# Reordering the VectorE schedule of the gating and slot-numbering pipeline in the third layer's per-tile loop

A Trainium2 kernel in raw Bass, reviewed for correctness before it was run.

## The reference

~~~python
import numpy as np
import jax
import jax.numpy as jnp
def _softmax(x, axis=-1):
    return jax.nn.softmax(x, axis=axis)
def _gelu(x):
    return jax.nn.gelu(x, approximate=True)
def _silu(x):
    return jax.nn.silu(x)
def _sigmoid(x):
    return jax.nn.sigmoid(x)
def _layernorm(x, axis=-1, eps=1e-05):
    m = jnp.mean(x, axis=axis, keepdims=True)
    v = jnp.var(x, axis=axis, keepdims=True)
    return (x - m) / jnp.sqrt(v + eps)
def _scatter_add(tgt, idx, src, axis=0):
    return tgt.at[idx].add(src)
def _segment_sum(src, seg, n):
    return jax.ops.segment_sum(src, seg, n)
kernel_name = 'mk_gnn_ffn_d2_gnn_r8_456778'
def setup_inputs(seed: int=0):
    np.random.seed(seed)
    _w = jnp.asarray
    def _rec_inputs():
        import jax
        import jax.numpy as jnp
        _gk = jax.random.key(seed)
        x = -0.0003713 + 1 * jax.random.normal(jax.random.fold_in(_gk, 1), (12500, 256), jnp.float32)
        _s = jax.random.randint(jax.random.fold_in(_gk, 2), (100000,), 0, 12500, jnp.int32)
        _d = jax.random.randint(jax.random.fold_in(_gk, 3), (100000,), 0, 12500, jnp.int32)
        _loop = jnp.arange(12500, dtype=jnp.int32)
        src = jnp.concatenate([_s, _d, _loop])
        dst = jnp.concatenate([_d, _s, _loop])
        _o = jnp.argsort(dst, stable=True)
        src = src[_o]
        dst = dst[_o]
        edge_type_8 = jax.random.randint(jax.random.fold_in(_gk, 13), (212500,), 0, 8, jnp.int32)
        edge_weight = jax.random.uniform(jax.random.fold_in(_gk, 14), (212500,), jnp.float32, 0.0, 1)
        return (x, src, dst, edge_type_8, edge_weight)
    x, src, dst, edge_type_8, edge_weight = _rec_inputs()
    def _L0_gnn_setup():
        import jax, jax.numpy as jnp
        import numpy as np
        N_NODES = 6250
        N_EDGES = 100000
        IN_FEAT = 256
        OUT_FEAT = 256
        NUM_RELS = 8
        NUM_BASES = 8
        SUBMAT_IN = IN_FEAT // NUM_BASES
        SUBMAT_OUT = OUT_FEAT // NUM_BASES
        key = jax.random.key(seed)
        k_h, k_w, k_src, k_dst, k_rel, k_norm = jax.random.split(key, 6)
        h = jax.random.normal(k_h, (N_NODES, IN_FEAT), dtype=jnp.float32)
        weight = jax.random.normal(k_w, (NUM_RELS, NUM_BASES * SUBMAT_IN * SUBMAT_OUT), dtype=jnp.float32) * 0.05
        edge_src = jax.random.randint(k_src, (N_EDGES,), 0, N_NODES, dtype=jnp.int32)
        edge_dst = jax.random.randint(k_dst, (N_EDGES,), 0, N_NODES, dtype=jnp.int32)
        edge_rel = jax.random.randint(k_rel, (N_EDGES,), 0, NUM_RELS, dtype=jnp.int32)
        edge_norm = jax.random.uniform(k_norm, (N_EDGES,), dtype=jnp.float32)
        return {'h': h, 'weight': weight, 'edge_src': edge_src, 'edge_dst': edge_dst, 'edge_rel': edge_rel, 'edge_norm': edge_norm}
    _L0_gnn_all = _L0_gnn_setup()
    _L0_gnn_in = {k: v for k, v in _L0_gnn_all.items() if k in ('weight',)}
    del _L0_gnn_all
    def _L0_ffn_setup():
        import jax, jax.numpy as jnp
        import numpy as np
        B, S, D = (8, 512, 256)
        H = 4 * D
        CAPACITY = 0.5
        key = jax.random.key(seed)
        ks = jax.random.split(key, 6)
        x = jax.random.normal(ks[0], (B, S, D), dtype=jnp.float32)
        attention_mask = jnp.zeros((B, 1, 1, S), dtype=jnp.float32)
        wr = jax.random.normal(ks[1], (D, 1), dtype=jnp.float32) * 0.02
        br = jnp.zeros((1,), dtype=jnp.float32)
        w1 = jax.random.normal(ks[2], (D, H), dtype=jnp.float32) * 0.02
        b1 = jnp.zeros((H,), dtype=jnp.float32)
        w2 = jax.random.normal(ks[3], (H, D), dtype=jnp.float32) * 0.02
        b2 = jnp.zeros((D,), dtype=jnp.float32)
        return {'x': x, 'attention_mask': attention_mask, 'wr': wr, 'br': br, 'w1': w1, 'b1': b1, 'w2': w2, 'b2': b2}
    _L0_ffn_all = _L0_ffn_setup()
    _L0_ffn_in = {k: v for k, v in _L0_ffn_all.items() if k in ('attention_mask', 'wr', 'br', 'w1', 'b1', 'w2', 'b2')}
    del _L0_ffn_all
    def _L1_gnn_setup():
        import jax, jax.numpy as jnp
        import numpy as np
        N = 12500
        E = 200000
        IN = 256
        H = 4
        C = 64
        key = jax.random.key(seed)
        k1, k2, k3, k4, k5, k6 = jax.random.split(key, 6)
        x = jax.random.normal(k1, (N, IN), dtype=jnp.float32)
        edge_index = jax.random.randint(k2, (2, E), 0, N, dtype=jnp.int64)
        W = jax.random.normal(k3, (IN, H * C), dtype=jnp.float32) * (1.0 / np.sqrt(IN))
        att_src = jax.random.normal(k4, (H, C), dtype=jnp.float32) * 0.1
        att_dst = jax.random.normal(k5, (H, C), dtype=jnp.float32) * 0.1
        bias = jax.random.normal(k6, (H * C,), dtype=jnp.float32) * 0.01
        return {'x': x, 'edge_index': edge_index, 'W': W, 'att_src': att_src, 'att_dst': att_dst, 'bias': bias}
    _L1_gnn_all = _L1_gnn_setup()
    _L1_gnn_in = {k: v for k, v in _L1_gnn_all.items() if k in ('W', 'att_src', 'att_dst', 'bias')}
    del _L1_gnn_all
    def _L1_ffn_setup():
        import jax, jax.numpy as jnp
        import numpy as np
        B, S, D, E, H, K = (4, 512, 256, 8, 512, 2)
        key = jax.random.key(seed)
        ks = jax.random.split(key, 6)
        x = jax.random.normal(ks[0], (B, S, D), jnp.float32)
        Wg = jax.random.normal(ks[1], (D, E), jnp.float32) * 0.02
        bg = jnp.zeros((E,), jnp.float32)
        W1 = jax.random.normal(ks[2], (E, D, H), jnp.float32) * 0.02
        b1 = jnp.zeros((E, H), jnp.float32)
        W2 = jax.random.normal(ks[3], (E, H, D), jnp.float32) * 0.02
        b2 = jnp.zeros((E, D), jnp.float32)
        return {'x': x, 'Wg': Wg, 'bg': bg, 'W1': W1, 'b1': b1, 'W2': W2, 'b2': b2}
    _L1_ffn_all = _L1_ffn_setup()
    _L1_ffn_in = {k: v for k, v in _L1_ffn_all.items() if k in ('Wg', 'bg', 'W1', 'b1', 'W2', 'b2')}
    del _L1_ffn_all
    return {'x': x, 'src': src, 'dst': dst, 'edge_type_8': edge_type_8, 'edge_weight': edge_weight, 'L0_gnn_weight': _L0_gnn_in['weight'], 'L0_ffn_attention_mask': _L0_ffn_in['attention_mask'], 'L0_ffn_wr': _L0_ffn_in['wr'], 'L0_ffn_br': _L0_ffn_in['br'], 'L0_ffn_w1': _L0_ffn_in['w1'], 'L0_ffn_b1': _L0_ffn_in['b1'], 'L0_ffn_w2': _L0_ffn_in['w2'], 'L0_ffn_b2': _L0_ffn_in['b2'], 'L1_gnn_W': _L1_gnn_in['W'], 'L1_gnn_att_src': _L1_gnn_in['att_src'], 'L1_gnn_att_dst': _L1_gnn_in['att_dst'], 'L1_gnn_bias': _L1_gnn_in['bias'], 'L1_ffn_Wg': _L1_ffn_in['Wg'], 'L1_ffn_bg': _L1_ffn_in['bg'], 'L1_ffn_W1': _L1_ffn_in['W1'], 'L1_ffn_b1': _L1_ffn_in['b1'], 'L1_ffn_W2': _L1_ffn_in['W2'], 'L1_ffn_b2': _L1_ffn_in['b2']}
def reference(x, src, dst, edge_type_8, edge_weight, L0_gnn_weight, L0_ffn_attention_mask, L0_ffn_wr, L0_ffn_br, L0_ffn_w1, L0_ffn_b1, L0_ffn_w2, L0_ffn_b2, L1_gnn_W, L1_gnn_att_src, L1_gnn_att_dst, L1_gnn_bias, L1_ffn_Wg, L1_ffn_bg, L1_ffn_W1, L1_ffn_b1, L1_ffn_W2, L1_ffn_b2):
    import jax
    import jax.numpy as jnp
    def _L0_gnn_ref(h, weight, edge_src, edge_dst, edge_rel, edge_norm):
        import jax, jax.numpy as jnp
        import numpy as np
        N_NODES = 6250
        N_EDGES = 100000
        IN_FEAT = 256
        OUT_FEAT = 256
        NUM_RELS = 8
        NUM_BASES = 8
        SUBMAT_IN = IN_FEAT // NUM_BASES
        SUBMAT_OUT = OUT_FEAT // NUM_BASES
        N, in_feat = h.shape
        R = weight.shape[0]
        msg = h[edge_src] * edge_norm[:, None]
        seg = edge_rel * N + edge_dst
        agg = jax.ops.segment_sum(msg, seg, num_segments=R * N)
        agg = agg.reshape(R, N, NUM_BASES, SUBMAT_IN)
        W = weight.reshape(R, NUM_BASES, SUBMAT_IN, SUBMAT_OUT)
        out = jnp.einsum('rnbi,rbio->nbo', agg, W)
        return out.reshape(N, NUM_BASES * SUBMAT_OUT)
    def _L0_ffn_ref(x, attention_mask, wr, br, w1, b1, w2, b2):
        import jax, jax.numpy as jnp
        import numpy as np
        B, S, D = (8, 512, 256)
        H = 4 * D
        CAPACITY = 0.5
        b, s, d = x.shape
        weights = (jnp.einsum('bsd,do->bso', x, wr) + br)[..., 0]
        k = max(1, int(CAPACITY * s))
        kk = k - 1 if k > 1 else 1
        _, idx = jax.lax.top_k(weights, k)
        sel_idx = idx[:, :kk]
        sel = jnp.take_along_axis(x, sel_idx[:, :, None], axis=1)
        h = jax.nn.gelu(jnp.einsum('bkd,dh->bkh', sel, w1) + b1)
        y = jnp.einsum('bkh,hd->bkd', h, w2) + b2
        w_sel = jnp.take_along_axis(weights, sel_idx, axis=1)
        y = y * w_sel[..., None]
        batch_idx = jnp.arange(b)[:, None]
        processed = jnp.zeros_like(x).at[batch_idx, sel_idx].set(y)
        return processed + x
    def _L1_gnn_ref(x, edge_index, W, att_src, att_dst, bias):
        import jax, jax.numpy as jnp
        import numpy as np
        N = 12500
        E = 200000
        IN = 256
        H = 4
        C = 64
        n = x.shape[0]
        loops = jnp.arange(n, dtype=edge_index.dtype)
        src = jnp.concatenate([edge_index[0], loops])
        dst = jnp.concatenate([edge_index[1], loops])
        xp = (x @ W).reshape(n, H, C)
        a_src = jnp.einsum('nhc,hc->nh', xp, att_src)
        a_dst = jnp.einsum('nhc,hc->nh', xp, att_dst)
        alpha = jax.nn.leaky_relu(a_src[src] + a_dst[dst], negative_slope=0.2)
        amax = jax.ops.segment_max(alpha, dst, num_segments=n)
        amax = jnp.where(jnp.isfinite(amax), amax, 0.0)
        ex = jnp.exp(alpha - amax[dst])
        denom = jax.ops.segment_sum(ex, dst, num_segments=n)
        w = ex / denom[dst]
        msg = xp[src] * w[..., None]
        agg = jax.ops.segment_sum(msg, dst, num_segments=n)
        out = agg.reshape(n, H * C) + bias
        return jax.nn.elu(out)
    def _L1_ffn_ref(x, Wg, bg, W1, b1, W2, b2):
        import jax, jax.numpy as jnp
        import numpy as np
        B, S, D, E, H, K = (4, 512, 256, 8, 512, 2)
        Bv, Sv, Dv = x.shape
        gate_scores = x @ Wg + bg
        _, idx = jax.lax.top_k(gate_scores, K)
        mask = jax.nn.one_hot(idx, E, dtype=x.dtype).sum(axis=-2)
        xf = x.reshape(-1, Dv)
        mf = mask.reshape(-1, E)
        h = jax.nn.gelu(jnp.einsum('td,edh->teh', xf, W1) + b1[None], approximate=False)
        y = jnp.einsum('teh,ehd->ted', h, W2) + b2[None]
        out = jnp.einsum('ted,te->td', y, mf)
        return out.reshape(Bv, Sv, Dv)
    edge_index = jnp.stack([src, dst])
    x = x + _L0_gnn_ref(_layernorm(x, axis=-1), L0_gnn_weight, src, dst, edge_type_8, edge_weight)
    x = x + _L0_ffn_ref(_layernorm(x, axis=-1)[None], L0_ffn_attention_mask, L0_ffn_wr, L0_ffn_br, L0_ffn_w1, L0_ffn_b1, L0_ffn_w2, L0_ffn_b2)[0]
    x = x + _L1_gnn_ref(_layernorm(x, axis=-1), edge_index, L1_gnn_W, L1_gnn_att_src, L1_gnn_att_dst, L1_gnn_bias)
    x = x + _L1_ffn_ref(_layernorm(x, axis=-1)[None], L1_ffn_Wg, L1_ffn_bg, L1_ffn_W1, L1_ffn_b1, L1_ffn_W2, L1_ffn_b2)[0]
    return x
_drawn_inputs = setup_inputs
def setup_inputs(seed=0):
    import zlib
    import numpy as np
    out = dict(_drawn_inputs(seed))
    spreads = {'L0_ffn_b1': (0.0, 0.8),
     'L0_ffn_b2': (0.0, 0.646),
     'L1_ffn_bg': (0.0, 0.1),
     'L1_ffn_b1': (0.0, 0.491),
     'L1_ffn_b2': (0.0, 0.1)}
    factors = {'L0_ffn_wr': 3.734,
     'L0_ffn_w1': 4.25,
     'L0_ffn_w2': 3.976,
     'L1_gnn_bias': 8.0,
     'L1_gnn_att_dst': 3.38}
    for name, (base, spread) in spreads.items():
        noise = np.random.default_rng([zlib.crc32(name.encode()), seed]).standard_normal(out[name].shape)
        drawn = base * np.exp(spread * noise) if base else spread * noise
        out[name] = jnp.asarray(drawn.astype(out[name].dtype))
    for name, factor in factors.items():
        out[name] = (out[name] * factor).astype(out[name].dtype)
    return out
~~~

## The kernel before

This version passed the check below.

Parts that the change does not touch are left out, as marked.

~~~python
from contextlib import ExitStack
import concourse.bass as bass
from concourse import mybir
F32 = mybir.dt.float32
I32 = mybir.dt.int32
ALU = mybir.AluOpType
ACT = mybir.ActivationFunctionType
AX = mybir.AxisListType
ds = bass.ds
P = 128
N = 12500
E = 212500
D = 256
HALVES = D // P
R = 8
NB, SB = 8, 32
H0 = 1024
KEEP = 12500 // 2 - 1
HEADS, CH = 4, 64
X, H1 = 8, 512
NT = -(-N // P)
NP = NT * P
ROW = -(-(-(-E // P)) // P) * P
CHUNKS = ROW
SPAN = 2
WIDE = SPAN * P
SPANS = CHUNKS // SPAN
ACC = NP + WIDE
KR = ROW // P
EPS = 1e-5
BIG = 1e30
U = 16
GRP = 4
ITER = CHUNKS // U
SELS = 4
PICKS = 8
PAIRS = NT // 2
CAP = NP + P
TILES = 2 * NT + X
RING = 7
# ... lines 41 to 49 left out
def wait_past(eng, semaphore, n):
    if not isinstance(n, int) or n > 0:
        eng.wait_ge(semaphore, n)
def gnn_kernel(nc, a, out):
    ctx = ExitStack()
    def dram(name, shape, dt=F32):
        return nc.dram_tensor(name, shape, dt, kind="Internal").ap()
# ... lines 57 to 65 left out
    with ctx:
        in_use = []
        def sem(name):
            in_use.append(nc.alloc_semaphore(name=name))
# ... lines 70 to 74 left out
        def at(stack, name, shape, dt=F32):
            return stack.enter_context(nc.sbuf_tensor(name, shape, dt))
        def bank(stack, name, *shape, banks=1):
            t = stack.enter_context(nc.psum_tensor(name, [P, 512 * banks], F32))
# ... lines 79 to 81 left out
            view = t[:, 0:size]
            return view.rearrange("p (a b) -> p a b", a=shape[0]) if len(shape) == 2 else view
        ident = at(ctx, "ident", [P, P])
        iota_i = at(ctx, "iota_i", [P, WIDE], I32)
# ... lines 86 to 108 left out
        with ExitStack() as st:
# ... lines 110 to 128 left out
            with nc.Block() as block:
# ... lines 130 to 190 left out
                def _(pe):
# ... lines 192 to 196 left out
                    def step(t, i, b, left):
                        pe.wait_ge(hT_ready, t + 1)
                        for k in range(HALVES):
# ... lines 200 to 202 left out
                            for c in range(R * P // 512):
                                mm = pe.matmul(psO[k][:, c * 512:(c + 1) * 512], hT[:, b, k, :],
                                               rel_w[:, k, c * 512:(c + 1) * 512], start=True, stop=True)
                            mm.then_inc(product[k], 1)
                    pe.wait_ge(w_in, 16)
# ... lines 208 to 210 left out
        def aggregate(name, table, sums, index, local, first, scale, per_head):
            with ExitStack() as st:
                rows = at(st, f"{name}_rows", [P, U, D])
                staged = at(st, f"{name}_staged", [P, U], I32)
                pick = at(st, f"{name}_pick", [P, PICKS, WIDE])
                apart = at(st, f"{name}_apart", [P, PICKS, WIDE]) if per_head else None
                scaled = at(st, f"{name}_scaled", [P, PICKS, D]) if per_head else None
                part = [bank(st, f"{name}_part{k}", HALVES, 512, banks=HALVES)[:, :, 0:WIDE] for k in range(SELS)]
                idx_taken, idx_ready, idx_seen = sem(f"{name}_idx_taken"), sem(f"{name}_idx_ready"), sem(f"{name}_idx_seen")
# ... lines 220 to 222 left out
                product, added, cleared = sem(f"{name}_product"), sem(f"{name}_added"), sem(f"{name}_cleared")
                rows_used, used_from = (rows_scaled, 0) if per_head else (product, 1)
                GROUPS = U // GRP
                with nc.Block() as block:
                    @block.scalar
                    def _(act):
                        def matrices(n, half, first_pass=False):
                            if not first_pass:
                                act.wait_ge(product, n * GRP - GRP + 1)
                            act.sem_inc(apart_go, 1)
# ... lines 233 to 241 left out
                        if per_head:
                            matrices(0, 0, True)
                            matrices(1, 1, True)
                        with act.Fori(1, ITER) as i:
                            for g in range(GROUPS):
# ... lines 247 to 258 left out
                    def _(pool):
                        def gathers(i, g, first_pass):
                            if not first_pass:
                                pool.wait_ge(rows_used, U * i - U + (g + 1) * GRP + used_from)
                            pool.wait_ge(idx_ready, GROUPS * i + g + 1)
# ... lines 264 to 269 left out
                        for g in range(GROUPS):
                            gathers(0, g, True)
                        with pool.Fori(1, ITER) as i:
                            for g in range(GROUPS):
                                gathers(i, g, False)
                    @block.tensor
                    def _(pe):
                        pe.sem_inc(product, 1)
                        with pe.Fori(0, ITER) as i:
                            for s in range(U):
                                c = i * U + s
                                if per_head:
                                    pe.wait_ge(rows_scaled, c + 1)
                                    pe.wait_ge(picked, i * GROUPS + s // GRP + 1)
                                else:
                                    pe.wait_ge(gathered[s], 16 * i + 16)
                                    pe.wait_ge(picked, c + 1)
                                if s % SPAN == 0:
                                    pe.wait_ge(added, i * (U // SPAN) + s // SPAN + 1)
                                for k in range(HALVES):
                                    left = scaled[:, s % PICKS, k * P:(k + 1) * P] if per_head else rows[:, s, k * P:(k + 1) * P]
                                    mm = pe.matmul(part[s // SPAN % SELS][:, k, :], left, pick[:, s % PICKS, :],
                                                   start=(s % SPAN == 0), stop=(s % SPAN == SPAN - 1))
                                mm.then_inc(product, 1)
                    @block.vector
                    def _(v):
# ... lines 296 to 312 left out
                        v.sem_inc(added, 3)
                        if not per_head:
                            matrix(0, 0)
                            matrix(1, 1)
                        v.wait_ge(cleared, 2)
                        with v.Fori(0, ITER) as i:
                            for s in range(0, U, 2 * SPAN):
                                d, w = i * (U // SPAN) + s // SPAN, s // SPAN
                                for j in range(2 * SPAN):
                                    if per_head:
                                        scaling(i, s + j)
                                    else:
                                        matrix(i * U + s + j + 2, (s + j + 2) % U)
                                both = v.value_load(first[0:1, ds(i * (U // SPAN // 2) + w // 2, 1)], min_val=0, max_val=2 ** 31 - 1)
# ... lines 327 to 530 left out
        with ExitStack() as st:
# ... lines 532 to 551 left out
            OPS = 9
            with nc.Block() as block:
# ... lines 554 to 565 left out
                def _(pe):
                    with pe.Fori(0, 33) as i:
                        pe.wait_ge(counted, i + 1)
                        pe.matmul(psC, ones[:, :], count[:, :], start=True, stop=True).then_inc(total, 1)
                    pe.wait_ge(counted, 34)
                    pe.wait_ge(tri, 1)
                    pe.matmul(psU, upto[:, :], same[:, :], start=True, stop=True)
                    pe.matmul(psA, ones[:, :], same[:, :], start=True, stop=True).then_inc(total, 1)
                @block.vector
                def _(v):
# ... lines 576 to 629 left out
        with ExitStack() as st:
            EXT = D + 2 * HEADS
# ... lines 632 to 749 left out
        CHANS = 2 * HEADS + 1 + HEADS
        share = at(chans, "share", [P, CHUNKS, HEADS])
        chan = at(chans, "chan", [P, CHANS, ROW])
        SRC, DST, LOOP, TOP = 0, HEADS, 2 * HEADS, 2 * HEADS + 1
        source = at(chans, "s6_source", [P, ROW], I32)
        with ExitStack() as st:
# ... lines 756 to 762 left out
            with nc.Block() as block:
# ... lines 764 to 795 left out
                def _(pool):
                    def gathers(i, g, first_pass):
                        if not first_pass:
                            pool.wait_ge(kept, U // GRP * i - U // GRP + g + 1)
                        pool.wait_ge(idx_ready, U // GRP * i + g + 1)
# ... lines 801 to 806 left out
                    for g in range(U // GRP):
                        gathers(0, g, True)
                    with pool.Fori(1, ITER) as i:
                        for g in range(U // GRP):
                            gathers(i, g, False)
        end_stage()
        with ExitStack() as st:
# ... lines 814 to 823 left out
            MAXES = HEADS + 1 + HEADS
# ... lines 825 to 836 left out
            TURNS = (MAXES, MAXES, HEADS, HEADS)
            with nc.Block() as block:
# ... lines 839 to 870 left out
                def _(v):
# ... lines 872 to 876 left out
                    def exchange(e, values, largest):
                        n, back = TURNS[e], e % 2
                        order = slice(None, None, -1 if back else 1)
                        then(v.tensor_copy(border[:, 1, 0:n], whole[:, back:back + 1].broadcast_to([P, n])))
                        v.tensor_copy(border[:, 0, 0:n], values).then_inc(border_ready, 1)
                        v.wait_ge(border_turned, e + 1)
                        then(v.tensor_copy(rowwise[0:n, 0, :], psB[0][0:n, :]))
                        if largest:
                            then(v.tensor_scalar(rowwise[0:n, 1, :], psB[1][0:n, :], 1.0, BIG, ALU.subtract, ALU.mult))
                        else:
                            then(v.tensor_copy(rowwise[0:n, 1, :], psB[1][0:n, :]))
                        none = -BIG if largest else 0.0
                        outside = slice(P, P + 1) if back else slice(0, 1)
                        inside = slice(0, P) if back else slice(1, P + 1)
                        then(v.memset(carry[0:n, outside], none))
                        v.tensor_tensor_scan(carry[0:n, inside][:, order], rowwise[0:n, 1, order], rowwise[0:n, 0, order], none,
                                             ALU.add if largest else ALU.mult, ALU.max if largest else ALU.add).then_inc(carry_ready, 1)
                        v.wait_ge(carry_turned, e + 1)
                        then(v.tensor_copy(start[:, 0:n], psS[:, 0:n]))
# ... lines 896 to 925 left out
                    for c in range(HEADS + 1):
                        then(v.tensor_tensor_scan(chan[:, DST + c, :], cut[:, :], chan[:, DST + c, :], -BIG, ALU.add, ALU.max))
                    exchange(0, chan[:, DST:DST + MAXES, ROW - 1:ROW].rearrange("p c o -> p (c o)"), True)
                    for c in range(MAXES):
                        then(v.tensor_tensor_scan(chan[:, DST + c, :], cut[:, :], chan[:, DST + c, :], start[:, c:c + 1], ALU.add, ALU.max))
                    to_all(1, DST, MAXES)
                    scores, dst_logits, tops = (chan[:, c:c + HEADS, :] for c in (SRC, DST, TOP))
                    for each in (scores, tops):
                        then(v.tensor_tensor(each, each, dst_logits, ALU.add))
                        for c in range(HEADS):
                            one = each[:, c, :]
                            then(v.scalar_tensor_tensor(out=one, in0=one, scalar=0.2, in1=one, op0=ALU.mult, op1=ALU.max))
                    v.tensor_tensor(scores, scores, tops, ALU.subtract).then_inc(scores_ready, 1)
                    v.wait_ge(scores_ready, 1)
# ... lines 940 to 962 left out
        with ExitStack() as st:
# ... lines 964 to 971 left out
            with nc.Block() as block:
# ... lines 973 to 981 left out
                def _(v):
                    v.wait_ge(edges_in, 16 * 5)
                    pair_up(v, first, alone, edges_ready)
                    v.tensor_tensor(local[:, :].rearrange("p (d j) -> p d j", j=SPAN),
                                    first_all[:, :].unsqueeze(2).broadcast_to([P, SPANS, SPAN]),
                                    ends[:, :].rearrange("p (d j) -> p d j", j=SPAN), ALU.subtract).then_inc(edges_ready, 1)
            aggregate("s8", xp_table, sums, index, local, first, share, True)
        end_stage()
        w1_b1 = at(ctx, "exp_w1_b1", [P, X, HALVES * H1 + H1 // P])
# ... lines 991 to 1001 left out
        with ExitStack() as st:
# ... lines 1003 to 1044 left out
            with nc.Block() as block:
# ... lines 1046 to 1067 left out
                def _(pool):
                    def step(t, i, b, left):
# ... lines 1070 to 1072 left out
                        pool.tensor_tensor(rstd[:, b, :], ve[:, b, :], neg_half[:, :], ALU.pow).then_inc(rstd_step, 1)
                        if not isinstance(t, int) or t > 1:
                            order(t - 2, b)
                        if not isinstance(t, int) or t > 4:
                            scatter(t - 5, 1 - b)
                    def order(t, b):
# ... lines 1079 to 1102 left out
                def _(act):
# ... lines 1104 to 1112 left out
                    def step(t, i, b, left):
# ... lines 1114 to 1117 left out
                            exp_below(t + 1, 1 - b)
                        act.wait_ge(turned, t + 1)
                        wait_past(act, scored, t - 1)
                        act.activation(hT[:, b, :, :], psH[b], ACT.Copy).then_inc(hT_ready, 1)
                        act.wait_ge(normed, t + 1)
                        act.wait_ge(held, t + 1)
                        act.sem_inc(kept_go, 1)
                        act.activation(sums[:, :, ds(t * P, P)], h[:, b, :].rearrange("p (k c) -> p k c", k=HALVES), ACT.Copy).then_inc(kept, 1)
                        if not isinstance(t, int) or t > 3:
                            move(t - 4, i - 2, b)
                    def move(t, i, b):
                        act.wait_ge(kept, t + 1)
                        act.wait_ge(placed, t + 1)
                        wait_past(act, scattered[b], 32 * i)
                        act.sem_inc(kept_go, 1)
                        act.activation(staged[:, b, :], slots[:, ds(t, 1), :].rearrange("p o j -> p (o j)"), ACT.Copy).then_inc(moved_done, 1)
                        act.activation(moved[:, b, :].rearrange("p (k c) -> p k c", k=HALVES), sums[:, :, ds(t * P, P)], ACT.Copy).then_inc(moved_done, 1)
                    hold(0, 0)
                    hold(1, 1)
                    exp_below(0, 0)
                    by_tiles(act, step, peel=3)
                    for t in range(NT - 4, NT):
                        move(t, t // 2, t % 2)
                @block.tensor
                def _(pe):
                    def unturn(t, b):
                        pe.wait_ge(held, t + 1)
                        for k in range(HALVES):
                            mm = pe.transpose(psX[b][:, k * P:(k + 1) * P], fixed[:, b, k, :], ident[:, :])
                        mm.then_inc(unturned, 1)
                    def number(t, b):
                        pe.wait_ge(masked, t + 1)
                        pe.matmul(psC[b][:, 0:X], upto[:, :], mask[:, b, :], start=True, stop=True)
                        pe.matmul(psC[b][:, X:2 * X], ones[:, :], mask[:, b, :], start=True, stop=True).then_inc(counted, 1)
                    def step(t, i, b, left):
                        if left == 2:
                            pe.wait_ge(z_done, t + 1)
                            unturn(t + 2, b)
                        pe.wait_ge(normed, t + 1)
                        wait_past(pe, hT_ready, t - 1)
                        for k in range(HALVES):
                            mm = pe.transpose(psH[b][:, k, :], h[:, b, k * P:(k + 1) * P], ident[:, :])
                        mm.then_inc(turned, 1)
                        pe.wait_ge(hT_ready, t + 1)
                        wait_past(pe, gated, t - 1)
                        for k in range(HALVES):
                            mm = pe.matmul(psR[b], hT[:, b, k, :], wg[:, k, :], start=(k == 0), stop=(k == HALVES - 1))
                        mm.then_inc(scored, 1)
                        if not isinstance(t, int) or t > 1:
                            number(t - 2, b)
                    unturn(0, 0)
                    unturn(1, 1)
                    pe.wait_ge(w_in, 48)
                    pe.wait_ge(const_i, 3)
                    by_tiles(pe, step, peel=3)
                    number(NT - 2, NT % 2)
                    number(NT - 1, (NT - 1) % 2)
                @block.vector
                def _(v):
                    def total(t, i, b):
                        v.wait_ge(unturned, t + 1)
                        v.tensor_tensor(z[:, b, :], psX[b], bias[:, :], ALU.add).then_inc(z_done, 1)
                    def positive(t, i, b):
                        v.wait_ge(x_in[b], 16 * i + 16)
                        v.wait_ge(z_done, t + 1)
                        v.scalar_tensor_tensor(out=part[:, b, :], in0=z[:, b, :], scalar=0.0, in1=x2[:, b, :],
                                               op0=ALU.max, op1=ALU.add).then_inc(part_done, 1)
                    def residual(t, i, b):
                        v.wait_ge(exp_done, t + 1)
                        v.wait_ge(part_done, t + 1)
                        wait_past(v, x3_out[b], 16 * i)
                        v.scalar_tensor_tensor(out=x3[:, b, :], in0=below[:, b, :], scalar=-1.0, in1=part[:, b, :],
                                               op0=ALU.add, op1=ALU.add).then_inc(x3_done, 1)
                    def stats(t, b):
                        v.wait_ge(x3_done, t + 1)
                        v.bn_stats(stat[:, b, :], x3[:, b, :]).then_inc(stats_done, 1)
                    def moment(t, b):
                        v.wait_ge(stats_done, t + 1)
                        v.sem_inc(stats_seen, 1)
                        v.bn_aggr(mv[:, b, :], stat[:, b, :]).then_inc(moments, 1)
                    def normalise(t, b):
                        v.wait_ge(rstd_step, 2 * t + 2)
                        wait_past(v, turned, t - 1)
                        wait_past(v, kept, t - 1)
                        v.tensor_scalar(h[:, b, :], x3[:, b, :], mv[:, b, 0:1], rstd[:, b, :],
                                        ALU.subtract, ALU.mult).then_inc(normed, 1)
                    def score(t, b):
                        v.wait_ge(scored, t + 1)
                        v.tensor_tensor(gate[:, b, :], psR[b], bg[:, :], ALU.add).then_inc(gated, 1)
                    def compare(t, b):
                        v.wait_ge(gated, t + 1)
                        other = gate[:, b, :].unsqueeze(1).broadcast_to([P, X, X])
                        own = gate[:, b, :].unsqueeze(2).broadcast_to([P, X, X])
                        v.tensor_tensor(ties[:, b, :, :], other, own, ALU.is_equal).then_inc(compared, 1)
                        v.tensor_tensor(wins[:, b, :, :], other, own, ALU.is_gt).then_inc(compared, 1)
                    def choose(t, b):
                        v.wait_ge(ordered, 2 * t + 2)
                        v.sem_inc(rank_go, 1)
                        v.tensor_reduce(rank[:, b, :], wins[:, b, :, :], AX.X, ALU.add).then_inc(ranked, 1)
                    def mark(t, b):
                        v.wait_ge(ranked, t + 1)
                        v.tensor_scalar(mask[:, b, :], rank[:, b, :], 2.0, None, ALU.is_lt).then_inc(masked, 1)
                        v.tensor_scalar(mask_all[:, ds(t, 1), :].rearrange("p o x -> p (o x)"), rank[:, b, :], 2.0, None, ALU.is_lt)
                    def assign(t, b):
                        v.wait_ge(counted, t + 1)
                        if not isinstance(t, int) or t > 0:
                            v.wait_ge(place_step, 5 * t)
                        v.tensor_tensor(place[:, b, :], psC[b][:, 0:X], count[:, :], ALU.add).then_inc(place_step, 1)
                    def count_on(t, b):
                        v.wait_ge(place_step, 5 * t + 1)
                        v.tensor_tensor(count[:, :], count[:, :], psC[b][:, X:2 * X], ALU.add).then_inc(place_step, 1)
                        v.tensor_copy(place_all[:, ds(t, 1), :].rearrange("p o x -> p (o x)"), place[:, b, :]).then_inc(place_step, 1)
                    def of_chosen(t, b):
                        v.wait_ge(place_step, 5 * t + 3)
                        v.tensor_tensor(place[:, b, :], place[:, b, :], mask[:, b, :], ALU.mult).then_inc(place_step, 1)
                    def two_places(t, b):
                        v.wait_ge(place_step, 5 * t + 4)
                        v.tensor_reduce(both[:, b, :], place[:, b, :], AX.X, ALU.add)
                        v.tensor_reduce(second[:, b, :], place[:, b, :], AX.X, ALU.max).then_inc(place_step, 1)
                    def note(t, b):
                        v.wait_ge(place_step, 5 * t + 5)
                        v.sem_inc(noted_go, 1)
                        v.tensor_copy(slots[:, ds(t, 1), 1], second[:, b, :])
                        v.tensor_tensor(slots[:, ds(t, 1), 0], both[:, b, :], second[:, b, :], ALU.subtract).then_inc(placed, 1)
                    def step(t, i, b, left):
                        one, two, three = (True, True, True) if not isinstance(t, int) else (t > 0, t > 1, t > 2)
                        if left:
                            total(t + 1, i + b, 1 - b)
                        if three:
                            assign(t - 3, 1 - b)
                        if left:
                            positive(t + 1, i + b, 1 - b)
                        if three:
                            count_on(t - 3, 1 - b)
                        normalise(t, b)
                        if three:
                            of_chosen(t - 3, 1 - b)
                        if two:
                            choose(t - 2, b)
                        if one:
                            score(t - 1, 1 - b)
                        if left:
                            residual(t + 1, i + b, 1 - b)
                        if two:
                            mark(t - 2, b)
                        if three:
                            two_places(t - 3, 1 - b)
                        if one:
                            compare(t - 1, 1 - b)
                        if left:
                            stats(t + 1, 1 - b)
                        if three:
                            note(t - 3, 1 - b)
                        if left:
                            moment(t + 1, 1 - b)
                    def last_places(t):
                        b = t % 2
                        assign(t, b)
                        count_on(t, b)
                        of_chosen(t, b)
                        two_places(t, b)
                        note(t, b)
                    v.wait_ge(const_i, 3)
                    v.tensor_scalar(lower[:, :, :], lower_i[:, :, :], 0.5, None, ALU.is_gt).then_inc(const, 1)
                    v.tensor_copy(base[:, :], base_i[:, :]).then_inc(const, 1)
                    v.tensor_copy(count[:, :], base_i[:, :]).then_inc(const, 1)
                    v.wait_ge(const, 3)
                    v.wait_ge(w_in, 48)
                    total(0, 0, 0)
                    positive(0, 0, 0)
                    residual(0, 0, 0)
                    stats(0, 0)
                    moment(0, 0)
                    by_tiles(v, step, peel=3)
                    score(NT - 1, (NT - 1) % 2)
                    compare(NT - 1, (NT - 1) % 2)
                    last_places(NT - 3)
                    for t in range(NT - 2, NT):
                        choose(t, t % 2)
                        mark(t, t % 2)
                        last_places(t)
        with ExitStack() as st:
            zeros = at(st, "s10_zeros", [P, D])
            line_i = at(st, "s10_line_i", [P, 1], I32)
            line = at(st, "s10_line", [P, 1])
            tile_i = at(st, "s10_tile_i", [1, TILES], I32)
            fill = at(st, "s10_fill", [P, X], I32)
            many_i = at(st, "s10_many_i", [P, X], I32)
            many = at(st, "s10_many", [P, X])
            end = at(st, "s10_end", [P, X])
            shift = at(st, "s10_shift", [P, X])
            both = at(st, "s10_both", [P, NT])
            second = at(st, "s10_second", [P, NT])
            over = at(st, "s10_over", [1, TILES, X])
            exp_f = at(st, "s10_exp_f", [1, TILES])
            begin = at(st, "s10_begin", [1, TILES])
            made10, zero_made, filled, step_done = sem("s10_made"), sem("s10_zero_made"), sem("s10_filled"), sem("s10_step_done")
            left_over_out, zeros_out = sem("s10_left_over_out"), sem("s10_zeros_out")
            with nc.Block() as block:
                @block.sync
                def _(sp):
                    sp.wait_ge(zero_made, 1)
                    sp.dma_start(exp_rows[X * CAP:X * CAP + X * P, :].rearrange("(k p) d -> p k d", p=P),
                                 zeros[:, :].unsqueeze(1).broadcast_to([P, X, D])).then_inc(left_over_out, 16)
                    sp.wait_ge(left_over_out, 16)
                @block.gpsimd
                def _(pool):
                    pool.iota(line_i[:, :], pattern=[[0, 1]], base=0, channel_multiplier=1).then_inc(made10, 1)
                    pool.iota(tile_i[:, :], pattern=[[1, TILES]], base=0, channel_multiplier=0).then_inc(made10, 1)
                    pool.wait_ge(zero_made, 1)
                    pool.wait_ge(filled, 1)
                    for e in range(X):
                        pool.indirect_dma_start(out=exp_rows[:, :], in_=zeros[:, :], in_offset=None,
                                                out_offset=bass.IndirectOffsetOnAxis(ap=fill[:, e:e + 1], axis=0)).then_inc(zeros_out, 16)
                    pool.wait_ge(zeros_out, 16 * X)
                @block.vector
                def _(v):
                    steps = [0]
                    def then(ins):
                        steps[0] += 1
                        ins.then_inc(step_done, 1)
                        v.wait_ge(step_done, steps[0])
                    v.memset(zeros[:, :], 0.0).then_inc(zero_made, 1)
                    v.wait_ge(made10, 2)
                    then(v.tensor_copy(line[:, :], line_i[:, :]))
                    v.tensor_scalar(fill[:, :], count[:, :], line[:, :], None, ALU.add).then_inc(filled, 1)
                    then(v.tensor_tensor(many[:, :], count[:, :], base[:, :], ALU.subtract))
                    then(v.tensor_scalar(many_i[:, :], many[:, :], float(P - 1), None, ALU.add))
                    then(v.tensor_scalar(many_i[:, :], many_i[:, :], P.bit_length() - 1, None, ALU.logical_shift_right))
                    then(v.tensor_copy(many[:, :], many_i[:, :]))
                    then(v.tensor_tensor_scan(end[:, :], ones[:, 0:X], many[:, :], 0.0, ALU.mult, ALU.add))
                    then(v.tensor_tensor(shift[:, :], end[:, :], many[:, :], ALU.subtract))
                    then(v.scalar_tensor_tensor(out=shift[:, :], in0=shift[:, :], scalar=float(P), in1=base[:, :],
                                                op0=ALU.mult, op1=ALU.subtract))
                    tile_of = tile_i[:, :].unsqueeze(2).broadcast_to([1, TILES, X])
                    then(v.tensor_tensor(over[:, :, :], tile_of, end[0:1, :].unsqueeze(1).broadcast_to([1, TILES, X]), ALU.is_ge))
                    then(v.tensor_reduce(exp_f[:, :], over[:, :, :], AX.X, ALU.add))
                    then(v.tensor_tensor(over[:, :, :], over[:, :, :], many[0:1, :].unsqueeze(1).broadcast_to([1, TILES, X]), ALU.mult))
                    then(v.tensor_reduce(begin[:, :], over[:, :, :], AX.X, ALU.add))
                    then(v.tensor_tensor(begin[:, :], tile_i[:, :], begin[:, :], ALU.subtract))
                    then(v.tensor_scalar(begin[:, :], begin[:, :], float(P), None, ALU.mult))
                    then(v.scalar_tensor_tensor(out=tile_row[:, :], in0=exp_f[:, :], scalar=float(CAP), in1=begin[:, :],
                                                op0=ALU.mult, op1=ALU.add))
                    then(v.tensor_scalar(tile_exp[:, :], exp_f[:, :], float(X - 1), None, ALU.min))
                    then(v.tensor_tensor(place_all[:, :, :], place_all[:, :, :], shift[:, :].unsqueeze(1).broadcast_to([P, NT, X]), ALU.add))
                    then(v.tensor_tensor(place_all[:, :, :], place_all[:, :, :], mask_all[:, :, :], ALU.mult))
                    then(v.tensor_reduce(both[:, :], place_all[:, :, :], AX.X, ALU.add))
                    then(v.tensor_reduce(second[:, :], place_all[:, :, :], AX.X, ALU.max))
                    then(v.tensor_tensor(slots[:, :, 0], both[:, :], second[:, :], ALU.subtract))
                    then(v.tensor_copy(slots[:, :, 1], second[:, :]))
        scores_of.close()
        with ExitStack() as st:
            rows = at(st, "s11_rows", [P, 2, D])
            hT = at(st, "s11_hT", [P, 2, HALVES, P])
            w1_now = at(st, "s11_w1_now", [P, 2, HALVES * H1 + H1 // P])
            w2_now = at(st, "s11_w2_now", [P, 2, H1 // P * D])
            b2_now = at(st, "s11_b2_now", [P, 2, D])
            hid = at(st, "s11_hid", [P, 2, H1 // P, P])
            y = at(st, "s11_y", [P, 2, D])
            psH = [bank(st, f"s11_psH{b}", HALVES, P) for b in range(2)]
            psG = [bank(st, f"s11_psG{b}", H1 // P, P) for b in range(2)]
            psY = [bank(st, f"s11_psY{b}", D) for b in range(2)]
            rows_in, y_out = [sem(f"s11_rows_in{b}") for b in range(2)], [sem(f"s11_y_out{b}") for b in range(2)]
            w1_go, w1_ready, w2_go, w2_ready, b2_ready = (sem(f"s11_{n}") for n in ("w1_go", "w1_ready", "w2_go", "w2_ready", "b2_ready"))
            turned, hT_ready, up_done, active, down_done, y_done = (sem(f"s11_{n}") for n in ("turned", "hT_ready", "up_done", "active", "down_done", "y_done"))
            def expert(eng, t):
                return eng.value_load(tile_exp[0:1, ds(t, 1)], min_val=0, max_val=X - 1)
            with nc.Block() as block:
                @block.sync
                def _(sp):
                    def load(t, b):
                        row = sp.value_load(tile_row[0:1, ds(t, 1)], min_val=0, max_val=X * CAP + X * P - P)
                        sp.dma_start(rows[:, b, :], exp_rows[ds(row, P), :]).then_inc(rows_in[b], 16)
                    def store(t, b):
                        sp.wait_ge(y_done, t + 1)
                        sp.dma_start(y_rows[ds(t * P, P), :], y[:, b, :]).then_inc(y_out[b], 16)
                    def step(t, i, b, left):
                        if left == 2:
                            sp.wait_ge(turned, t + 1)
                            load(t + 2, b)
                        if not isinstance(t, int) or t > 0:
                            store(t - 1, 1 - b)
                    load(0, 0)
                    load(1, 1)
                    by_tiles(sp, step, TILES // 2)
                    store(TILES - 1, (TILES - 1) % 2)
                    for b in range(2):
                        sp.wait_ge(y_out[b], 16 * (TILES // 2))
                @block.scalar
                def _(act):
                    def copy_hT(t, b):
                        act.wait_ge(turned, t + 1)
                        wait_past(act, up_done, t - 1)
                        act.activation(hT[:, b, :, :], psH[b], ACT.Copy).then_inc(hT_ready, 1)
                    def second_weights(t, b):
                        e = expert(act, t)
                        wait_past(act, down_done, t - 1)
                        act.sem_inc(w2_go, 1)
                        act.activation(w2_now[:, b, :], w2[:, ds(e, 1), :].rearrange("p o n -> p (o n)"), ACT.Copy).then_inc(w2_ready, 1)
                    def gelu(t, b):
                        act.wait_ge(up_done, t + 1)
                        wait_past(act, down_done, t - 1)
# ... lines 1420 to 1496 left out
        with ExitStack() as st:
# ... lines 1498 to 1505 left out
            ROUNDS = NT // RING
# ... lines 1507 to 1512 left out
            with nc.Block() as block:
# ... lines 1514 to 1543 left out
                def _(pool):
                    def step(i, s):
                        if not isinstance(i, int):
                            pool.wait_ge(total_done, i * RING - RING + s + 1)
                        pool.wait_ge(staged_done, i * RING + s + 1)
# ... lines 1549 to 1610 left out
def kernel(**inputs):
# ... lines 1612 to 1615 left out
    aps = {n[3:]: nc.dram_tensor(n, v.shape, mybir.dt.from_np(v.dtype), kind="ExternalInput").ap() for n, v in arrays.items()}
    out = nc.dram_tensor("out", (NP, D), F32, kind="ExternalOutput").ap()
# ... lines 1618 to 1621 left out
~~~

## The change

The vector engine's `step` in the routing stage interleaves several chains of short dependent operations belonging to different tiles. The change spreads the slot-numbering chain (`assign`, `count_on`, `of_chosen`, `two_places`, `note`) more evenly. `note` moves across the step boundary: it now runs near the start of the following step as `note(t - 4, b)`, guarded by a new flag `four`. A single `note(NT - 4, NT % 2)` after the loop finishes the tile that is left over.

~~~diff
--- before.py
+++ after.py
@@ -1239,36 +1239,36 @@
                         v.sem_inc(noted_go, 1)
                         v.tensor_copy(slots[:, ds(t, 1), 1], second[:, b, :])
                         v.tensor_tensor(slots[:, ds(t, 1), 0], both[:, b, :], second[:, b, :], ALU.subtract).then_inc(placed, 1)
                     def step(t, i, b, left):
-                        one, two, three = (True, True, True) if not isinstance(t, int) else (t > 0, t > 1, t > 2)
+                        one, two, three, four = (True,) * 4 if not isinstance(t, int) else (t > 0, t > 1, t > 2, t > 3)
                         if left:
                             total(t + 1, i + b, 1 - b)
+                        if four:
+                            note(t - 4, b)
+                        if left:
+                            positive(t + 1, i + b, 1 - b)
+                        normalise(t, b)
                         if three:
                             assign(t - 3, 1 - b)
-                        if left:
-                            positive(t + 1, i + b, 1 - b)
-                        if three:
-                            count_on(t - 3, 1 - b)
-                        normalise(t, b)
-                        if three:
-                            of_chosen(t - 3, 1 - b)
                         if two:
                             choose(t - 2, b)
                         if one:
                             score(t - 1, 1 - b)
                         if left:
                             residual(t + 1, i + b, 1 - b)
+                        if three:
+                            count_on(t - 3, 1 - b)
                         if two:
                             mark(t - 2, b)
-                        if three:
-                            two_places(t - 3, 1 - b)
                         if one:
                             compare(t - 1, 1 - b)
+                        if three:
+                            of_chosen(t - 3, 1 - b)
                         if left:
                             stats(t + 1, 1 - b)
                         if three:
-                            note(t - 3, 1 - b)
+                            two_places(t - 3, 1 - b)
                         if left:
                             moment(t + 1, 1 - b)
                     def last_places(t):
                         b = t % 2
@@ -1290,8 +1290,9 @@
                     moment(0, 0)
                     by_tiles(v, step, peel=3)
                     score(NT - 1, (NT - 1) % 2)
                     compare(NT - 1, (NT - 1) % 2)
+                    note(NT - 4, NT % 2)
                     last_places(NT - 3)
                     for t in range(NT - 2, NT):
                         choose(t, t % 2)
                         mark(t, t % 2)
~~~

## The check

The check is the build for the chip, then a run in the instruction-level simulator with its race detector on. The run must end, and the outputs must be finite and agree with the reference within bounds. The ways it can end:

A. it passes
B. a data race: two accesses to the same memory (SBUF, PSUM or DRAM) that nothing orders, a PSUM bank conflict among them
C. a semaphore race: a wait that different increments can meet, or an increment or clear that is not ordered with a wait and can change what the wait sees
D. deadlock or hang: instructions wait on each other for ever, whether the build finds the cycle, the simulator stops, or the run times out
E. NaN or inf turns up in an output or on the way
F. wrong values: finite, but they differ from the reference by more than the check allows
G. a read of memory that was never written or still holds another tile's data, or an access out of bounds
H. the build refuses the kernel: no space, an operand or instruction that the hardware rules do not allow, or a check of the builder such as low-precision accumulation
I. the chip stops the program with an error

## The review, before the run

Only VectorE program order changes. No operand, shape or increment does. The risks are a missed or doubled `note`, a wrong buffer half, a new wait cycle, or a WAR that relied on the old order.

**Trips and counts.** NT = 98. `by_tiles` is not shown, but ScalarE's and GpSimd's `t - 4` and `t - 5` under the same `peel=3` imply integer t = 0..5 first, then symbolic t from 6.
- `four` first holds at t = 4, giving `note(0)`. The step at t = 97 gives `note(93)`.
- The tail adds `note(94)`, and `last_places` adds 95, 96 and 97. That makes 98 increments of `placed`, each tile once and in order.
- `move(97)` waits for 98.
- The smallest symbolic index is 6 - 4 = 2, so `ds(t, 1)` stays in range.

**Buffer half.** t - 4 has the parity of t, so `b` is right. Tile 94 has parity 0 and `NT % 2` is 0.

**`place_step` chain.** Per tile it is still assign +1, count_on +2, of_chosen +1, two_places +1.
- `note(t-4)` waits for 5(t-4)+5 = 5(t-3). That is reached by `two_places(t-4)` at the end of the previous step.
- `assign(t-3)` waits for the same value and still follows `note(t-4)`.
- Within the chain the order of operations is exactly the old one, including the tail. `both`, `second`, `place` and `count` therefore keep their ordering.
- `two_places(t-3)` overwrites the half that `note(t-5)` read. `assign(t-4)` lies between them in program order, and its increment is covered by the later wait, as before.

**`mask`.** `mark(t-2, b)` now precedes `of_chosen(t-3, 1 - b)`, but they use different halves.
- The last VectorE reader of half b is `of_chosen(t-4)` in step t-1. `assign(t-3)` waits for its completion before `mark(t-2)`.
- TensorE's read in `number(t-4)` was closed by the `counted` wait of `assign(t-4)`.

**`psC` banks.** This is the first candidate for a PSUM conflict.
- `number(t-2)` writes `psC[b]` only after `masked` from `mark(t-2)`. The readers `assign(t-4)` and `count_on(t-4)` are complete by `assign(t-3)`'s wait.
- `count_on(t-3)` reads the other half and still precedes `mark(t-2)`.
- `number(t-1)` reuses that other half only after `mark(t-1)` in the next step.
- The helper `bank` allocates 512 fp32 columns per tensor, so the halves are in separate banks.

**Deadlock.** ScalarE's `move(t-4)` now depends on a `note` in VectorE's own step t.
- Before reaching it, ScalarE already waits with `act.wait_ge(normed, t + 1)`. `normalise(t)` comes after `note(t-4)` on VectorE, so no new edge closes a cycle.
- `note` itself waits only on VectorE's own `place_step`.
- `total(t+1)`, ahead of it, needs `unturn(t+1)` from TensorE's step t-1. That follows `number(t-4)`, satisfied by `mark(t-4)` in VectorE's step t-2.
- `assign(t-3)` needs `number(t-3)` at the end of TensorE's step t-1, which needs `mark(t-3)` from VectorE's step t-1. It is later than before, which only relaxes things.
- `normalise(t)` needs GpSimd's step t. That sits behind `scatter(t-6)`, which needs `move(t-6)` and so `note(t-6)` in VectorE's step t-2.

**Other chains.** `total`, `positive`, `normalise`, `choose`, `score`, `residual`, `mark`, `compare`, `stats` and `moment` keep their relative order. `gate`, `ties`, `wins`, `rank`, `x3` and `h` are therefore unaffected.

**Same-engine RAW.** The Trainium skill's VectorE page says program order alone does not make a result visible to the next instruction. Every moved consumer still carries its explicit `place_step` wait.

**`slots`.** Each tile has its own column, and ScalarE reads it after `placed`.

**Numerics.** The same operations run on the same values.

The least trusted place is the step boundary that `note` crosses, with its tail call and ScalarE's tighter wait on `placed`. The counts and parity close it. What remains is the unseen `by_tiles` and GpSimd code.

A 93%, B 2%, C 1%, D 2%, E 0%, F 1%, G 0%, H 1%, I 0%.
Forecast: A.

## The result

The version passed the check.

## An earlier try

An earlier version of this change deadlocked:

~~~text
DeadlockException: Deadlock detected!
simulate(): machine quiescent with 21 timeline(s) still parked — deadlock:
  core 0 I-4539: parked on SemWait { wait: SyncWait { sync_type: semaphore, id: 138, ant_name: Some("s9_moved_done"), wait_mode: sem_ge_imm, wait_value: Some(192), wait_reg: None }, receive_overhead_ns: 8 }
  core 0 I-4828: parked on SemWait { wait: SyncWait { sync_type: semaphore, id: 135, ant_name: Some("s9_placed"), wait_mode: sem_ge_imm, wait_value: Some(96), wait_reg: None }, receive_overhead_ns: 4 }
  core 0 I-5005: parked on DeviceAcquire { device: Engine { engine: PE, component: WAIT_STAGE }, role: OTHER, parts: DeviceParts { mask: 65535, mode: 0 } }
  core 0 I-5005: parked on SemWait { wait: SyncWait { sync_type: semaphore, id: 132, ant_name: Some("s9_masked"), wait_mode: sem_ge_imm, wait_value: Some(97), wait_reg: None }, receive_overhead_ns: 29 }
  core 0 I-5006: parked on DeviceAcquire { device: Engine { engine: PE, component: WAIT_STAGE }, role: OTHER, parts: DeviceParts { mask: 65535, mode: 0 } }
  core 0 I-5008: parked on DeviceAcquire { device: Engine { engine: PE, component: WAIT_STAGE }, role: OTHER, parts: DeviceParts { mask: 65535, mode: 0 } }
[cut]
~~~

From that version to this one:

~~~diff
--- before.py
+++ after.py
@@ -1286,19 +1286,19 @@
                     total(0, 0, 0)
                     positive(0, 0, 0)
                     residual(0, 0, 0)
                     stats(0, 0)
                     moment(0, 0)
                     by_tiles(v, step, peel=3)
                     score(NT - 1, (NT - 1) % 2)
                     compare(NT - 1, (NT - 1) % 2)
                     note(NT - 4, NT % 2)
-                    note(NT - 3, (NT - 3) % 2)
+                    last_places(NT - 3)
                     for t in range(NT - 2, NT):
                         choose(t, t % 2)
                         mark(t, t % 2)
                         last_places(t)
         with ExitStack() as st:
             zeros = at(st, "s10_zeros", [P, D])
             line_i = at(st, "s10_line_i", [P, 1], I32)
             line = at(st, "s10_line", [P, 1])
             tile_i = at(st, "s10_tile_i", [1, TILES], I32)
~~~

## Which parts matter

Each of these was run through the same check:

- the change without its part at lines 1243 to 1254 (from `one, two, three = (True, True, True) if not isinstance(t, int) else (t`) of the kernel before: failed with a data race ("RaceCondition: Single-core race (core 0) / READ(s9_place) without proper synchronization with prior op WRITE(s9_place) which is DVE instruction #7112, but this READ is only synchronized with DVE instructions through #7110. / Prior Instruction I-5111 : DVE TensorTensor wait:S[s9_place_step]>=3 out=[dt.float32@s9_place_set:[[16, 128], [1, 8]]] in=[dt.float32@s9_place_set:[[16, 128], [1, 8]], dt.float32@s9_mask_set:[[16, 128], [1, 8]]] op=AluOpType.mult  update:S[s9_place_step]++1")
- the change without its part at lines 1261 to 1267 (from `if two:`) of the kernel before: deadlocked ("DeadlockException: Deadlock detected! / simulate(): machine quiescent with 14 timeline(s) still parked — deadlock: /   core 0 I-4281: parked on SemWait { wait: SyncWait { sync_type: semaphore, id: 115, ant_name: Some("s9_part_done"), wait_mode: sem_ge_imm, wait_value: Some(6), wait_reg: None }, receive_overhead_ns: 0 }")
- the change without its part at lines 1270 to 1270 (from `note(t - 3, 1 - b)`) of the kernel before: deadlocked ("DeadlockException: Deadlock detected! / simulate(): machine quiescent with 7 timeline(s) still parked — deadlock: /   core 0 I-4281: parked on SemWait { wait: SyncWait { sync_type: semaphore, id: 115, ant_name: Some("s9_part_done"), wait_mode: sem_ge_imm, wait_value: Some(6), wait_reg: None }, receive_overhead_ns: 0 }")

## Why

The change reorders one engine's program and moves `note` across the step boundary. Every link of each tile's chain kept its wait and still runs once, and the tail finishes what the loop leaves. The arithmetic is unchanged.

**The chain.** Per tile, `place_step` gains 1 from `assign`, 2 from `count_on`, 1 from `of_chosen` and 1 from `two_places`, so 5 in all. Each link after `assign(0)` waits for the count its predecessor leaves, for example `v.wait_ge(place_step, 5 * t + 3)` in `of_chosen`. New work may stand between the links, but the order of the links must stay, and each must run exactly once.

The left-out parts show both sides of this.

- Without lines 1243 to 1254, the step keeps the old `count_on` and `of_chosen` and also gains the new ones, so both run twice. The named write waits for `place_step` 3, as both runs of `of_chosen(0)` do; it is most likely the first. The repeated `count_on(0)` waits only for 1 and the repeated `of_chosen(0)` only for 3. Both counts are already met, so neither waits for that write. The detector rejected a read of `place`, although every reader of `place` in the printed code is on the writer's own engine. The message does not name the reader. The first in program order is the copy in the repeated `count_on`.
- Without lines 1261 to 1267, `count_on` and `of_chosen` are missing. In the step for t = 3, `assign(0)` brings the count to 1, then `two_places(0)` waits for 4.
- Without line 1270, `two_places` is missing. In the same step the count reaches 4, then `note(0)` waits for 5.

In both deadlocks VectorE is the only engine that raises `place_step`, and it stops in front of its own wait. `positive(4)` has already run in that step and `positive(5)` belongs to the next. So `part_done` stands at 5, which fits the parked wait for 6. VectorE's own parked line is not in the printed excerpts.

**The tail.** The last loop step, t = 97, runs `assign` to `two_places` for tile 94 and `note(93)`. What is left, besides `score(97)` and `compare(97)`, is `note(94)` and the whole chain for tile 95, then `choose`, `mark` and the chain for tiles 96 and 97.

The earlier try had `note(NT - 3, (NT - 3) % 2)` where `last_places(NT - 3)` now stands. After tile 94 the count is 95 × 5 = 475, and `note(95)` waits for 480. The instructions that could still raise it come later on VectorE, so it never passes. `mark(96)` also stands behind it.

The printed parks agree. `placed` 96 is the wait of `move(95)`, with 95 notes done. `masked` 97 is the wait of `number(96)`. `moved_done` 192 equals two increments for each of 96 moves.

**ScalarE.** `move(t - 4)` in ScalarE's step t now needs `note(t - 4)` from VectorE's step t. ScalarE passes `act.wait_ge(normed, t + 1)` first. On VectorE, `normalise(t)` comes after that `note`, so no cycle closes.

**Buffer halves.** t - 4 has the parity of t, so `b` is right. `mark(t - 2, b)` overwrites the `mask` half that `of_chosen(t - 4)` read a step earlier. The wait of `two_places(t - 4)` already covers that read. The same counting keeps VectorE's reads of a `psC` bank ahead of TensorE's next write to it.

**Not settled.** Removing only `note(NT - 4, NT % 2)` was not run. By count `placed` would end at 97 while `move(97)` waits for 98, and `move(94)` could pass on the increment of `note(95)`. No run tested the `mask` or `psC` order by itself. `by_tiles` and most of the GpSimd code are left out above.

## On a chip

The pass leaves open whether the new order is any faster, and no timing is shown. In `two_places` and `note` the first instruction has no increment of its own and relies on that of the next; the detector accepted this, the code had it before the change, and nothing shown tests it on a chip.

## The review in hindsight

The forecast was right. Two counts decided it. One was "That makes 98 increments of `placed`, each tile once and in order", which covers the loop, the tail call and `last_places`. The other was the per-tile total of 5 on `place_step`.

The review gave least trust to "the step boundary that `note` crosses, with its tail call". The earlier try deadlocked exactly there, with a missing chain for tile 95.

Its line that "Every moved consumer still carries its explicit `place_step` wait" is true of the code. The run in which `of_chosen` and `count_on` ran twice shows the limit of that argument: the repeated links carried their waits too, but the counts were already met, and the detector rejected a read of `place`.

The `move(t-4)` argument, that ScalarE has already waited for a later VectorE instruction, settled ScalarE's tighter wait on `placed` without any run. The GpSimd link through `scatter(t-6)` leaned on lines left out above, and the review said so.

## What to carry to other kernels

When a software-pipelined chain is shifted by a step, list for each tile which links the loop runs and which the tail must run, and count the semaphore from the last loop trip to the end. A tail that drops part of a chain can stop the engine on a count that only it could raise. Check also that no link runs twice: a repeated link finds its wait already met, so that wait does not order it after work done since the count was reached. The Trainium skill's VectorE page says program order on that engine does not make a result visible to the next instruction, so check that a wait which covers the producer's completion stands before each moved consumer.
